# First full version of a Macaron block (half-FFN, Mamba mixer, half-FFN) in hand-synchronised Bass, with a two-thread instruction scheduler and split float32r matmuls

A Trainium2 kernel in raw Bass, reviewed for correctness before it was run.

## The reference

~~~python
import numpy as np
import jax
import jax.numpy as jnp
def _softmax(x, axis=-1):
    return jax.nn.softmax(x, axis=axis)
def _gelu(x):
    return jax.nn.gelu(x, approximate=True)
def _silu(x):
    return jax.nn.silu(x)
def _sigmoid(x):
    return jax.nn.sigmoid(x)
def _layernorm(x, axis=-1, eps=1e-05):
    m = jnp.mean(x, axis=axis, keepdims=True)
    v = jnp.var(x, axis=axis, keepdims=True)
    return (x - m) / jnp.sqrt(v + eps)
def _scatter_add(tgt, idx, src, axis=0):
    return tgt.at[idx].add(src)
def _segment_sum(src, seg, n):
    return jax.ops.segment_sum(src, seg, n)
kernel_name = 'mk_macaron_d1_jaxref_r4_0ed17a'
def setup_inputs(seed: int=0):
    np.random.seed(seed)
    _w = jnp.asarray
    def _L0_attn_setup():
        import jax, jax.numpy as jnp
        from jax import lax
        import numpy as np
        EPS = 1e-05
        def _rms(v, w):
            return v * lax.rsqrt(jnp.mean(v * v, axis=-1, keepdims=True) + EPS) * w
        def _selective_scan(u, delta, A, Bm, Cm, D, gate):
            Bsz, I, L = u.shape
            N = A.shape[1]
            def step(s, inp):
                u_t, d_t, B_t, C_t = inp
                dA = jnp.exp(d_t[..., None] * A)
                dBu = d_t[..., None] * B_t[:, None, :] * u_t[..., None]
                s = dA * s + dBu
                y = jnp.einsum('bin,bn->bi', s, C_t)
                return (s, y)
            xs = (u.transpose(2, 0, 1), delta.transpose(2, 0, 1), Bm.transpose(1, 0, 2), Cm.transpose(1, 0, 2))
            s0 = jnp.zeros((Bsz, I, N), u.dtype)
            _, ys = lax.scan(step, s0, xs)
            y = ys.transpose(1, 2, 0) + D[:, None] * u
            return y * jax.nn.silu(gate)
        key = jax.random.key(seed)
        ks = jax.random.split(key, 13)
        H, I, N, K, R = (512, 1024, 16, 4, 128)
        B, L = (2, 512)
        sc = lambda d: 1.0 / np.sqrt(d)
        return {'x': jax.random.normal(ks[0], (B, L, H), jnp.float32), 'W_in': jax.random.normal(ks[1], (2 * I, H), jnp.float32) * sc(H), 'conv_w': jax.random.normal(ks[2], (I, K), jnp.float32) * sc(K), 'conv_b': jax.random.normal(ks[3], (I,), jnp.float32) * 0.01, 'Wx': jax.random.normal(ks[4], (R + 2 * N, I), jnp.float32) * sc(I), 'dt_ln_w': jnp.ones((R,), jnp.float32), 'b_ln_w': jnp.ones((N,), jnp.float32), 'c_ln_w': jnp.ones((N,), jnp.float32), 'Wdt': jax.random.normal(ks[5], (I, R), jnp.float32) * sc(R), 'dt_bias': jax.random.normal(ks[6], (I,), jnp.float32) * 0.1 - 4.0, 'A': -jax.random.uniform(ks[7], (I, N), jnp.float32, 0.5, 16.0), 'D': jnp.ones((I,), jnp.float32), 'Wout': jax.random.normal(ks[8], (H, I), jnp.float32) * sc(I)}
    _L0_attn_in = _L0_attn_setup()
    def _L0_ffn_setup():
        import jax, jax.numpy as jnp
        import numpy as np
        HIDDEN = 512
        INTER = 1408
        B, S = (2, 512)
        def _ternary(key, shape):
            return jax.random.randint(key, shape, -1, 2).astype(jnp.float32)
        key = jax.random.key(seed)
        ks = jax.random.split(key, 7)
        x = jax.random.normal(ks[0], (B, S, HIDDEN), dtype=jnp.float32)
        gate_w = _ternary(ks[1], (INTER, HIDDEN))
        up_w = _ternary(ks[2], (INTER, HIDDEN))
        down_w = _ternary(ks[3], (HIDDEN, INTER))
        gate_s = jax.random.uniform(ks[4], (INTER,), minval=0.01, maxval=0.1, dtype=jnp.float32)
        up_s = jax.random.uniform(ks[5], (INTER,), minval=0.01, maxval=0.1, dtype=jnp.float32)
        down_s = jax.random.uniform(ks[6], (HIDDEN,), minval=0.01, maxval=0.1, dtype=jnp.float32)
        return {'x': x, 'gate_w': gate_w, 'up_w': up_w, 'down_w': down_w, 'gate_s': gate_s, 'up_s': up_s, 'down_s': down_s}
    _L0_ffn_in = _L0_ffn_setup()
    _d = {'L0_attn_x': _L0_attn_in['x'], 'L0_attn_W_in': _L0_attn_in['W_in'], 'L0_attn_conv_w': _L0_attn_in['conv_w'], 'L0_attn_conv_b': _L0_attn_in['conv_b'], 'L0_attn_Wx': _L0_attn_in['Wx'], 'L0_attn_dt_ln_w': _L0_attn_in['dt_ln_w'], 'L0_attn_b_ln_w': _L0_attn_in['b_ln_w'], 'L0_attn_c_ln_w': _L0_attn_in['c_ln_w'], 'L0_attn_Wdt': _L0_attn_in['Wdt'], 'L0_attn_dt_bias': _L0_attn_in['dt_bias'], 'L0_attn_A': _L0_attn_in['A'], 'L0_attn_D': _L0_attn_in['D'], 'L0_attn_Wout': _L0_attn_in['Wout'], 'L0_ffn_gate_w': _L0_ffn_in['gate_w'], 'L0_ffn_up_w': _L0_ffn_in['up_w'], 'L0_ffn_down_w': _L0_ffn_in['down_w'], 'L0_ffn_gate_s': _L0_ffn_in['gate_s'], 'L0_ffn_up_s': _L0_ffn_in['up_s'], 'L0_ffn_down_s': _L0_ffn_in['down_s']}
    _x0 = _d['L0_attn_x']
    _d['L0_attn_x'] = jax.random.normal(jax.random.fold_in(jax.random.key(seed), 1), (4, 1024, 512), dtype=_x0.dtype)
    del _x0
    return _d
def reference(L0_attn_x, L0_attn_W_in, L0_attn_conv_w, L0_attn_conv_b, L0_attn_Wx, L0_attn_dt_ln_w, L0_attn_b_ln_w, L0_attn_c_ln_w, L0_attn_Wdt, L0_attn_dt_bias, L0_attn_A, L0_attn_D, L0_attn_Wout, L0_ffn_gate_w, L0_ffn_up_w, L0_ffn_down_w, L0_ffn_gate_s, L0_ffn_up_s, L0_ffn_down_s):
    def _L0_attn_ref(x, W_in, conv_w, conv_b, Wx, dt_ln_w, b_ln_w, c_ln_w, Wdt, dt_bias, A, D, Wout):
        import jax, jax.numpy as jnp
        from jax import lax
        import numpy as np
        EPS = 1e-05
        def _rms(v, w):
            return v * lax.rsqrt(jnp.mean(v * v, axis=-1, keepdims=True) + EPS) * w
        def _selective_scan(u, delta, A, Bm, Cm, D, gate):
            Bsz, I, L = u.shape
            N = A.shape[1]
            def step(s, inp):
                u_t, d_t, B_t, C_t = inp
                dA = jnp.exp(d_t[..., None] * A)
                dBu = d_t[..., None] * B_t[:, None, :] * u_t[..., None]
                s = dA * s + dBu
                y = jnp.einsum('bin,bn->bi', s, C_t)
                return (s, y)
            xs = (u.transpose(2, 0, 1), delta.transpose(2, 0, 1), Bm.transpose(1, 0, 2), Cm.transpose(1, 0, 2))
            s0 = jnp.zeros((Bsz, I, N), u.dtype)
            _, ys = lax.scan(step, s0, xs)
            y = ys.transpose(1, 2, 0) + D[:, None] * u
            return y * jax.nn.silu(gate)
        proj = jnp.einsum('blh,oh->bol', x, W_in)
        h, gate = jnp.split(proj, 2, axis=1)
        I = h.shape[1]
        K = conv_w.shape[1]
        conv = lax.conv_general_dilated(h, conv_w[:, None, :], window_strides=(1,), padding=[(K - 1, 0)], dimension_numbers=('NCH', 'OIH', 'NCH'), feature_group_count=I)
        h = jax.nn.silu(conv + conv_b[None, :, None])
        ssm_p = jnp.einsum('bil,oi->blo', h, Wx)
        R = Wdt.shape[1]
        N = A.shape[1]
        ts, Bm, Cm = jnp.split(ssm_p, [R, R + N], axis=-1)
        ts = _rms(ts, dt_ln_w)
        Bm = _rms(Bm, b_ln_w)
        Cm = _rms(Cm, c_ln_w)
        dt = jnp.einsum('blr,ir->bil', ts, Wdt)
        delta = jax.nn.softplus(dt + dt_bias[None, :, None])
        y = _selective_scan(h, delta, A, Bm, Cm, D, gate)
        return jnp.einsum('bil,hi->blh', y, Wout)
    def _L0_ffn_ref(x, gate_w, up_w, down_w, gate_s, up_s, down_s):
        import jax, jax.numpy as jnp
        import numpy as np
        HIDDEN = 512
        INTER = 1408
        B, S = (2, 512)
        def _ternary(key, shape):
            return jax.random.randint(key, shape, -1, 2).astype(jnp.float32)
        b, s, h = x.shape
        xf = x.reshape(b * s, h)
        g = jnp.einsum('th,ih->ti', xf, gate_w) * gate_s
        u = jnp.einsum('th,ih->ti', xf, up_w) * up_s
        hdn = jax.nn.silu(g) * u
        out = jnp.einsum('ti,hi->th', hdn, down_w) * down_s
        return out.reshape(b, s, -1)
    x = L0_attn_x
    x = x + 0.5 * _L0_ffn_ref(_layernorm(x, axis=-1), L0_ffn_gate_w, L0_ffn_up_w, L0_ffn_down_w, L0_ffn_gate_s, L0_ffn_up_s, L0_ffn_down_s)
    x = x + _L0_attn_ref(_layernorm(x, axis=-1), L0_attn_W_in, L0_attn_conv_w, L0_attn_conv_b, L0_attn_Wx, L0_attn_dt_ln_w, L0_attn_b_ln_w, L0_attn_c_ln_w, L0_attn_Wdt, L0_attn_dt_bias, L0_attn_A, L0_attn_D, L0_attn_Wout)
    x = x + 0.5 * _L0_ffn_ref(_layernorm(x, axis=-1), L0_ffn_gate_w, L0_ffn_up_w, L0_ffn_down_w, L0_ffn_gate_s, L0_ffn_up_s, L0_ffn_down_s)
    return x
_drawn_inputs = setup_inputs
def setup_inputs(seed=0):
    import zlib
    import numpy as np
    out = dict(_drawn_inputs(seed))
    spreads = {'L0_attn_dt_ln_w': (1.0, 0.6),
     'L0_attn_b_ln_w': (1.0, 0.6),
     'L0_attn_c_ln_w': (1.0, 0.6),
     'L0_attn_D': (1.0, 0.2)}
    factors = {'L0_attn_conv_b': 8.0, 'L0_attn_dt_bias': 49.936, 'L0_attn_Wx': 8.0, 'L0_attn_Wdt': 8.0}
    for name, (base, spread) in spreads.items():
        noise = np.random.default_rng([zlib.crc32(name.encode()), seed]).standard_normal(out[name].shape)
        drawn = base * np.exp(spread * noise) if base else spread * noise
        out[name] = jnp.asarray(drawn.astype(out[name].dtype))
    for name, factor in factors.items():
        out[name] = (out[name] * factor).astype(out[name].dtype)
    return out
~~~

## The kernel

A first version; none has passed the check yet.

The kernel runs layernorm and half-FFN, a selective-scan mixer, and a second half-FFN over 4096 tokens in eight chunks of 512. Matmuls use float32r operands split into a high and a low part, with three products accumulated in PSUM. A main thread (projections, FFNs, norms) and a scan thread are recorded separately. They are merged per engine by time keys, so the scan of one chunk overlaps the dense work of its neighbours. Counters give each operation a completion token, and `play` emits the waits and increments.

~~~python
from contextlib import ExitStack
import numpy as np
import concourse.bass as bass
from concourse import mybir
P = 128
TC = 512
NCH = 8
H = 512
NI = 8
N = 16
J = 11
R = 128
HALO = 3
SLOTS = 4
GU, DN, WIN, WO = 0, 2 * J, 2 * J + 12, 2 * J + 28
NPIECE = 2 * J + 12 + 16 + 8
EPS = 1e-5
F32 = mybir.dt.float32
F32R = mybir.dt.float32r
ALU = mybir.AluOpType
ACT = mybir.ActivationFunctionType
C_GS, C_US, C_DS, C_CW, C_CB, C_DTB, C_D, C_A = 0, 11, 22, 26, 58, 66, 74, 82
C_TLN = 210
NCONST = 211
class Queue:
    def __init__(self):
        self.items = []
    def add(self, key, waits, fn, sem):
        self.items.append((key, len(self.items), waits, fn, sem))
    def flush(self, out):
        self.items.sort(key=lambda x: (x[0], x[1]))
        out.extend(self.items)
        self.items = []
class Counter:
    def __init__(self, handle):
        self.handle = handle
        self.n = 0
    def up(self, by):
        self.n += by
        return (self, self.n)
class Thread:
    def __init__(self, queues, counters):
        self.q = queues
        self.c = counters
        self.now = 0.0
    def op(self, eng, fn, *waits, key=None):
        done = self.c[eng].up(1)
        self.q[eng].add(self.now if key is None else key, waits, fn, (self.c[eng], 1))
        return done
    def quiet(self, eng, fn, *waits, key=None):
        self.q[eng].add(self.now if key is None else key, waits, fn, None)
    def dma(self, counter, out, in_, *waits, key=None):
        done = counter.up(16)
        self.q["sp"].add(self.now if key is None else key, waits,
                         lambda e: e.dma_start(out, in_), (counter, 16))
        return done
def play(eng, items):
    passed = {}
    for _, _, waits, fn, sem in items:
        for w in waits:
            if w is None:
                continue
            counter, value = w
            if passed.get(id(counter), 0) < value:
                passed[id(counter)] = value
                eng.wait_ge(counter.handle, value)
        ins = fn(eng)
        if sem is not None:
            ins.then_inc(sem[0].handle, sem[1])
def macaron(nc, x_in, wp_in, wx_in, wdt_in, const_in, lnw_in, ident_in, out):
    ctx = ExitStack()
    with ctx:
        def sb(name, shape, dt=F32):
            return ctx.enter_context(nc.sbuf_tensor(name, shape, dt))
        def counter(name):
            return Counter(ctx.enter_context(nc.semaphore(name)))
        def dram(name, shape, dt=F32):
            return nc.dram_tensor(name, shape, dt).ap()
        wsp = dram("wsp", [NPIECE, P, 2, 512])
        xn_d = [dram(f"xn{s}_d", [NCH * TC, H]) for s in range(3)]
        x2_d = dram("x2_d", [NCH * TC, H])
        x3_d = dram("x3_d", [NCH * TC, H])
        u_d = dram("u_d", [NCH, NI, P, TC])
        sg_d = dram("sg_d", [NCH, NI, P, TC])
        dl_d = dram("dl_d", [NCH, NI, P, TC])
        du_d = dram("du_d", [NCH, NI, P, TC])
        b_d = dram("b_d", [NCH, N, TC])
        y_d = dram("y_d", [NCH * TC, NI * P])
        wring = sb("wring", [P, SLOTS, 2, 512], F32R)
        wxs = sb("wxs", [P, 2, NI, R + 2 * N], F32R)
        wdts = sb("wdts", [P, 2, NI * P], F32R)
        xnb = sb("xnb", [P, 4, H])
        xT = sb("xT", [P, 2, 4, TC], F32R)
        act = sb("act", [P, 2, J, TC], F32R)
        th = sb("th", [P, 2, TC])
        aa = sb("aa", [P, 2, TC])
        hd = sb("hd", [P, 2, TC])
        tb = sb("tb", [P, 8, TC])
        hb = sb("hb", [P, 2, TC + 4])
        ssb = sb("ssb", [P, 4, R + 2 * N])
        ssq = sb("ssq", [P, 4, 3])
        rr = sb("rr", [P, 4, 3])
        bn = sb("bn", [P, 4, 32])
        bT = sb("bT", [P, P])
        st = sb("st", [P, 4, 6])
        mv = sb("mv", [P, 4, 2])
        ve = sb("ve", [P, 4])
        rs = sb("rs", [P, 4])
        mhalf = sb("mhalf", [P, 12])
        hsave = sb("hsave", [P, NI, 4])
        cst = sb("cst", [P, NCONST])
        csh = sb("csh", [P, 11 + 11 + 4 + 40])
        lnw = sb("lnw", [P, 2 * N])
        ident = sb("ident", [P, P])
        dls = sb("dls", [P, 4, TC])
        dus = sb("dus", [P, 4, TC])
        bring = sb("bring", [P, 3, TC])
        sbuf = sb("sbuf", [P, 3, 4, TC])
        acc = sb("acc", [P, 2, 4, 512])
        carry = sb("carry", [P, N, NI])
        cT = sb("cT", [P, 2, 4, N])
        pm = [ctx.enter_context(nc.psum_tensor(f"pm{i}", [P, 512], F32)) for i in range(2)]
        pa = [ctx.enter_context(nc.psum_tensor(f"pa{i}", [P, 512], F32)) for i in range(2)]
        pt = [ctx.enter_context(nc.psum_tensor(f"pt{i}", [P, 512], F32)) for i in range(4)]
        q = {e: Queue() for e in ("sp", "act", "dve", "pool", "pe")}
        done = {e: [] for e in q}
        M = Thread(q, {e: counter("m_" + e) for e in q})
        S = Thread(q, {e: counter("s_" + e) for e in q})
        def ld(name, n=1):
            return [counter(f"{name}{i}") for i in range(n)]
        l_const, l_w, l_wst = ld("l_const"), ld("l_w", SLOTS), ld("l_wst", 4)
        l_xn, l_x, st_x, st_xn = ld("l_xn")[0], ld("l_x")[0], ld("st_x")[0], ld("st_xn")[0]
        st_u, st_g, st_dl, l_u = ld("st_u", 2), ld("st_g", 2), ld("st_dl", 2), ld("l_u", 2)
        st_b, l_y, l_g = ld("st_b")[0], ld("l_y", 2), ld("l_g", 2)
        l_dl, l_du, l_b, st_y = ld("l_dl", 4), ld("l_du", 4), ld("l_b", 3), ld("st_y", 2)
        stores = []
        def col(i, n=1):
            return cst[:, i:i + n]
        H_GS, H_US, H_DS, H_CW, H_CB = 0, 11, 22, 26, 58
        hc = lambda i: csh[:, i:i + 1]
        c0 = l_const[0]
        for dst, src in ((cst[:, :], const_in), (ident[:, :], ident_in),
                         (lnw[:, :], lnw_in.broadcast_to([P, 2 * N]))):
            t_const = M.dma(c0, dst, src)
        t_half = M.op("pool", lambda e: e.memset(mhalf[:, :], -0.5))
        t_bn0 = M.op("pool", lambda e: e.memset(bn[:, :, :], 0.0))
        t_h1 = M.op("dve", lambda e: e.tensor_scalar(csh[:, 0:11], col(C_GS, 11), 0.5, None, ALU.mult), t_const)
        M.op("dve", lambda e: e.tensor_tensor(csh[:, 11:22], csh[:, 0:11], col(C_US, 11), ALU.mult), t_h1)
        t_csh = M.op("dve", lambda e: e.tensor_scalar(csh[:, 22:66], col(C_DS, 44), 0.5, None, ALU.mult))
        stage_w = tb[:, :, :].rearrange("p a b -> p (a b)")
        t_wx = M.dma(c0, stage_w[:, 0:NI * 160], wx_in)
        t_wd = M.dma(c0, stage_w[:, 2048:3072], wdt_in)
        t_wd2 = M.op("dve", lambda e: e.tensor_scalar(stage_w[:, 2048:3072], stage_w[:, 2048:3072],
                                                      col(C_TLN), None, ALU.mult), t_wd)
        wxv = wxs[:, :, :, :].rearrange("p a k n -> p a (k n)")
        t_a = M.op("act", lambda e: e.activation(wxv[:, 0, :], stage_w[:, 0:NI * 160], ACT.Copy), t_wd)
        t_b = M.op("act", lambda e: e.activation(wdts[:, 0, :], stage_w[:, 2048:3072], ACT.Copy), t_wd2)
        M.op("dve", lambda e: e.tensor_tensor(wxv[:, 1, :], stage_w[:, 0:NI * 160], wxv[:, 0, :],
                                              ALU.subtract), t_a)
        t_wsplit = M.op("dve", lambda e: e.tensor_tensor(wdts[:, 1, :], stage_w[:, 2048:3072],
                                                         wdts[:, 0, :], ALU.subtract), t_b)
        raw = [sbuf[:, 0, r, :] for r in range(4)]
        t_raw_free, t_slot_free, piece_ready = [None] * 4, [None] * SLOTS, {}
        l_raw = ld("l_raw", 4)
        st_p = ld("st_p", SLOTS)
        split_done = [None] * NPIECE
        for n in range(NPIECE):
            r, s = n % 4, n % SLOTS
            def load(n=n, r=r):
                return M.dma(l_raw[r], raw[r], wp_in[n], t_raw_free[r])
            if n < 3:
                split_done[n] = load()
            if n + 3 < NPIECE:
                r3 = (n + 3) % 4
                split_done[n + 3] = M.dma(l_raw[r3], raw[r3], wp_in[n + 3], t_raw_free[r3])
            t_ld = split_done[n]
            t_hi = M.op("act", lambda e, r=r, s=s: e.activation(wring[:, s, 0, :], raw[r], ACT.Copy),
                        t_ld, t_slot_free[s])
            t_lo = M.op("dve", lambda e, r=r, s=s: e.tensor_tensor(
                wring[:, s, 1, :], raw[r], wring[:, s, 0, :], ALU.subtract), t_hi)
            t_raw_free[r] = t_lo
            t_slot_free[s] = M.dma(st_p[s], wsp[n], wring[:, s, :, :].bitcast(F32), t_lo)
            piece_ready[n] = t_slot_free[s]
        t_setup_tail = list(t_raw_free)
        plan = []
        ring_pos = [0, 0]
        ring_tok = {}
        def ring_load():
            k = ring_pos[0]
            if k < len(plan):
                ring_pos[0] += 1
                s = k % SLOTS
                ring_tok[k] = M.dma(l_w[s], wring[:, s, :, :].bitcast(F32), wsp[plan[k]], t_slot_free[s],
                                    piece_ready[plan[k]])
        def piece(n):
            k = ring_pos[1]
            assert plan[k] == n, (k, plan[k], n)
            while ring_pos[0] < min(k + SLOTS, len(plan)):
                if ring_pos[0] >= SLOTS and ring_pos[0] - SLOTS >= k:
                    break
                ring_load()
            ring_pos[1] += 1
            return k % SLOTS, ring_tok[k]
        def release(slot, tok):
            t_slot_free[slot] = tok
        bank_n = [0]
        bank_free = [(), ()]
        def bank():
            b = bank_n[0] % 2
            bank_n[0] += 1
            return b, bank_free[b]
        PARTS = ((0, 0), (0, 1), (1, 0))
        def mm(b, lhs, rhs, nk, n, waits, last):
            total = 3 * nk
            i = 0
            for pw, px in PARTS:
                for k in range(nk):
                    i += 1
                    f = lambda e, pw=pw, px=px, k=k, first=(i == 1), end=(i == total): e.matmul(
                        pm[b][:, 0:n], lhs(pw, k), rhs(px, k), start=first, stop=end)
                    if i == total:
                        t = M.op("pe", f)
                    else:
                        M.quiet("pe", f, *(waits if i == 1 else ()))
                    M.now += n / 2400.0
            return t
        def turn(b, blocks, waits):
            for i, (dst, src) in enumerate(blocks):
                f = lambda e, dst=dst, src=src: e.matmul(dst, src, ident[:, :], is_transpose=True,
                                                         start=True, stop=True)
                w = (t_const,) + tuple(waits) if i == 0 else ()
                if i == len(blocks) - 1:
                    t = M.op("pe", f, *w)
                else:
                    M.quiet("pe", f, *w)
                M.now += 0.107
            return t
        free = {}
        def freed(name):
            return free.get(name, ())
        def split(b_or_src, hi, lo, t_src, hi_eng="act", lo_eng="dve", waits=()):
            t_hi = M.op(hi_eng, lambda e: e.activation(hi, b_or_src, ACT.Copy), t_src, *waits)
            t_lo = M.op(lo_eng, lambda e: e.tensor_tensor(lo, b_or_src, hi, ALU.subtract), t_hi)
            return t_hi, t_lo
        def load_xn(s, c, ready):
            src = xn_d[s][c * TC:(c + 1) * TC, :].rearrange("(t p) h -> p t h", p=P)
            return M.dma(l_xn, xnb[:, :, :], src, *freed("xnb"), *ready)
        def make_xT(t_in):
            toks = []
            for k in range(4):
                b, w = bank()
                t = turn(b, [(pm[b][:, t * P:(t + 1) * P], xnb[:, t, k * P:(k + 1) * P])
                             for t in range(4)], (t_in, *w))
                t_hi, t_lo = split(pm[b][:, :], xT[:, 0, k, :], xT[:, 1, k, :], t, waits=freed("xT"))
                bank_free[b] = (t_hi, t_lo)
                toks += [t_hi, t_lo]
            free["xnb"] = (t,)
            return tuple(toks[-2:])
        ln_out = {}
        x_ready = {}
        def stats(tt, t_x):
            t = M.op("dve", lambda e: e.bn_stats(st[:, tt, :], tb[:, 4 + tt, :]), t_x)
            return M.op("dve", lambda e: e.bn_aggr(mv[:, tt, :], st[:, tt, :]), t)
        def normalise(s, c, t_mv):
            t = M.op("dve", lambda e: e.tensor_scalar(ve[:, :], mv[:, :, 1], EPS, None, ALU.add), t_mv)
            t = M.op("pool", lambda e: e.tensor_tensor(rs[:, :], ve[:, :], mhalf[:, 0:4], ALU.pow), t, t_half)
            for tt in range(4):
                t_xn = M.op("dve", lambda e, tt=tt: e.tensor_scalar(
                    tb[:, tt, :], tb[:, 4 + tt, :], mv[:, tt, 0:1], rs[:, tt:tt + 1],
                    ALU.subtract, ALU.mult), t, *freed("tb0"))
            dst = xn_d[s][c * TC:(c + 1) * TC, :].rearrange("(t p) h -> p t h", p=P)
            ln_out[s, c] = M.dma(st_xn, dst, tb[:, 0:4, :], t_xn)
            free["tb0"] = (ln_out[s, c],)
            free["tb4"] = free.get("tb4", ()) + (t_xn,)
        def pre_norm(c):
            t = M.dma(l_x, tb[:, 4:8, :], x_in[c * TC:(c + 1) * TC, :].rearrange("(t p) h -> p t h", p=P),
                      *freed("tb4"))
            for tt in range(4):
                t_mv = stats(tt, t)
            free["tb4"] = ()
            normalise(0, c, t_mv)
        def tail(nk, first_piece, scale, t_act, x_src, x_dst, s, c, last_out=False):
            t_x = M.dma(l_x, tb[:, 4:8, :], x_src[c * TC:(c + 1) * TC, :].rearrange("(t p) h -> p t h", p=P),
                        *freed("tb4"), *x_ready.get((id(x_src), c), ()))
            kp = [k for k in (4, 4, 3) if k][:(nk + 3) // 4] if nk == 11 else [4] * (nk // 4)
            n_piece = first_piece
            for ht in range(4):
                b, w = bank()
                i, done_mm = 0, 3 * nk
                base = 0
                for kk in kp:
                    slot, t_w = piece(n_piece)
                    n_piece += 1
                    for pw, px in PARTS:
                        for k in range(kk):
                            i += 1
                            f = lambda e, pw=pw, px=px, k=k, base=base, slot=slot, first=(i == 1), end=(i == done_mm): e.matmul(
                                pm[b][:, :], wring[:, slot, pw, k * P:(k + 1) * P], act[:, px, base + k, :],
                                start=first, stop=end)
                            ws = ((t_w,) if (pw, px, k) == (0, 0, 0) else ()) + (
                                (*w, *t_act) if i == 1 else ())
                            if (pw, px) == (1, 0) and k == kk - 1:
                                t = M.op("pe", f, *ws)
                            else:
                                M.quiet("pe", f, *ws)
                            M.now += 0.213
                    release(slot, t)
                    base += kk
                if isinstance(scale, float):
                    fn = lambda e, ht=ht, b=b: e.activation(tb[:, ht, :], pm[b][:, :], ACT.Copy, scale=scale)
                else:
                    fn = lambda e, ht=ht, b=b: e.activation(tb[:, ht, :], pm[b][:, :], ACT.Copy,
                                                            scale=hc(scale + ht))
                t_o = M.op("act", fn, t, t_csh, *freed("tb0"))
                bank_free[b] = (t_o,)
            free["act"] = (t,)
            for tt in range(4):
                b, w = bank()
                t = turn(b, [(pm[b][:, ht * P:(ht + 1) * P], tb[:, ht, tt * P:(tt + 1) * P])
                             for ht in range(4)], (t_o, *w))
                t_r = M.op("dve", lambda e, b=b, tt=tt: e.tensor_tensor(
                    tb[:, 4 + tt, :], pm[b][:, :], tb[:, 4 + tt, :], ALU.add), t, t_x)
                bank_free[b] = (t_r,)
                if not last_out:
                    t_mv = stats(tt, t_r)
            free["tb0"] = (t,)
            t_s = M.dma(st_x, x_dst[c * TC:(c + 1) * TC, :].rearrange("(t p) h -> p t h", p=P),
                        tb[:, 4:8, :], t_r)
            x_ready[id(x_dst), c] = (t_s,)
            free["tb4"] = (t_s,)
            if last_out:
                stores.append(t_s)
            else:
                normalise(s, c, t_mv)
        def ffn(first, c):
            s_in, s_out = (0, 1) if first else (2, None)
            t_xT = make_xT(xn_tok.pop((s_in, c)))
            prefetch()
            for j in range(J):
                r = j % 2
                slot, t_w = piece(GU + 2 * j)
                b, w = bank()
                t = mm(b, lambda p, k: wring[:, slot, p, k * P:(k + 1) * P], lambda p, k: xT[:, p, k, :],
                       4, TC, (t_w, *w, *(t_xT if j == 0 else ())), None) if False else gemm(b, slot, t_w, w, t_xT)
                t_th = M.op("act", lambda e, b=b, r=r, j=j: e.activation(
                    th[:, r, :], pm[b][:, :], ACT.Tanh, scale=hc(H_GS + j)), t, t_csh, *freed(("th", r)))
                t_a = M.op("dve", lambda e, b=b, r=r: e.scalar_tensor_tensor(
                    aa[:, r, :], th[:, r, :], 1.0, pm[b][:, :], ALU.add, ALU.mult), t_th, *freed(("aa", r)))
                free["th", r] = (t_a,)
                bank_free[b] = (t_a,)
                slot, t_w = piece(GU + 2 * j + 1)
                b, w = bank()
                t = gemm(b, slot, t_w, w, t_xT)
                t_h = M.op("dve", lambda e, b=b, r=r, j=j: e.scalar_tensor_tensor(
                    hd[:, r, :], aa[:, r, :], hc(H_US + j), pm[b][:, :], ALU.mult, ALU.mult),
                    t, t_a, *freed(("hd", r)))
                free["aa", r] = (t_h,)
                bank_free[b] = (t_h,)
                t_hi, t_lo = split(hd[:, r, :], act[:, 0, j, :], act[:, 1, j, :], t_h, waits=freed("act"))
                free["hd", r] = (t_hi, t_lo)
            free["xT"] = (t,)
            if first:
                tail(J, DN, H_DS, (t_hi, t_lo), x_in, x2_d, 1, c)
            else:
                tail(J, DN, H_DS, (t_hi, t_lo), x3_d, out, None, c, last_out=True)
        def gemm(b, slot, t_w, w, t_xT):
            t = mm(b, lambda p, k: wring[:, slot, p, k * P:(k + 1) * P], lambda p, k: xT[:, p, k, :],
                   4, TC, (t_w, *w, *t_xT), None)
            release(slot, t)
            return t
        scan_ready = {}
        post_ready = {}
        def prep(c):
            even = c % 2 == 0
            t_xT = make_xT(xn_tok.pop((1, c)))
            prefetch()
            u_tok = []
            for i in range(NI):
                r = i % 2
                slot, t_w = piece(WIN + i)
                b, w = bank()
                t = gemm(b, slot, t_w, w, t_xT)
                t_h = M.op("act", lambda e, b=b, r=r: e.activation(
                    hb[:, r, HALO:HALO + TC], pm[b][:, :], ACT.Copy), t, *freed(("hb", r)))
                bank_free[b] = (t_h,)
                if even:
                    t_halo = M.op("dve", lambda e, r=r: e.memset(hb[:, r, 0:HALO], 0.0), *freed(("hb", r)))
                    t_sv = M.op("dve", lambda e, r=r, i=i: e.tensor_copy(
                        hsave[:, i, 0:HALO], hb[:, r, TC:TC + HALO]), t_h)
                else:
                    t_halo = M.op("dve", lambda e, r=r, i=i: e.tensor_copy(
                        hb[:, r, 0:HALO], hsave[:, i, 0:HALO]), t_h, hs_tok[i])
                    t_sv = t_halo
                hs_tok[i] = t_sv
                cw = lambda k, i=i: hc(H_CW + 4 * i + k)
                t_c = M.op("dve", lambda e, r=r, i=i, cw=cw: e.tensor_scalar(
                    aa[:, r, :], hb[:, r, 0:TC], cw(0), hc(H_CB + i), ALU.mult, ALU.add),
                    t_h, t_halo, t_csh, *freed(("aa", r)))
                for k in range(1, 4):
                    t_c = M.op("dve", lambda e, r=r, k=k, cw=cw: e.scalar_tensor_tensor(
                        aa[:, r, :], hb[:, r, k:k + TC], cw(k), aa[:, r, :], ALU.mult, ALU.add), t_c)
                free["hb", r] = (t_c,)
                t_th = M.op("act", lambda e, r=r: e.activation(th[:, r, :], aa[:, r, :], ACT.Tanh),
                            t_c, *freed(("th", r)))
                t_u = M.op("dve", lambda e, r=r: e.scalar_tensor_tensor(
                    hd[:, r, :], th[:, r, :], 1.0, aa[:, r, :], ALU.add, ALU.mult), t_th, *freed(("hd", r)))
                free["th", r] = (t_u,)
                free["aa", r] = (t_u,)
                t_hi, t_lo = split(hd[:, r, :], act[:, 0, i, :], act[:, 1, i, :], t_u, waits=freed("act"))
                t_st = M.dma(st_u[r], u_d[c, i], hd[:, r, :], t_u)
                u_tok.append(t_st)
                free["hd", r] = (t_hi, t_lo, t_st)
            sq_junk = tb[:, 4, 0:R]
            for tt in range(4):
                b, w = bank()
                t = mm(b, lambda p, k, tt=tt: act[:, p, k, tt * P:(tt + 1) * P],
                       lambda p, k: wxs[:, p, k, :], NI, R + 2 * N, (*w, t_hi, t_lo, t_wsplit), None)
                t_s = M.op("act", lambda e, b=b, tt=tt: e.activation(
                    ssb[:, tt, :], pm[b][:, 0:R + 2 * N], ACT.Copy), t, *freed("ssb"))
                for a, (lo, hi_) in enumerate(((0, R), (R, R + N), (R + N, R + 2 * N))):
                    t_q = M.op("act", lambda e, b=b, tt=tt, a=a, lo=lo, hi_=hi_: e.activation(
                        tb[:, 4, P * a:P * a + hi_ - lo], pm[b][:, lo:hi_], ACT.Square,
                        accum_out=ssq[:, tt, a:a + 1]),
                        t_s, *(freed("tb4") if tt == 0 else (t_q,)))
                bank_free[b] = (t_q,)
            free["act"] = (t,)
            t1 = M.op("dve", lambda e: e.tensor_scalar(rr[:, :, 0:1], ssq[:, :, 0:1], 1.0 / R, EPS,
                                                       ALU.mult, ALU.add), t_q)
            t2 = M.op("dve", lambda e: e.tensor_scalar(rr[:, :, 1:3], ssq[:, :, 1:3], 1.0 / N, EPS,
                                                       ALU.mult, ALU.add))
            t_rr = M.op("pool", lambda e: e.tensor_tensor(
                rr[:, :, :].rearrange("p a b -> p (a b)"), rr[:, :, :].rearrange("p a b -> p (a b)"),
                mhalf[:, :], ALU.pow), t1, t2)
            tsn = tb[:, 5, :]
            for tt in range(4):
                t_ts = M.op("dve", lambda e, tt=tt: e.tensor_scalar(
                    tsn[:, tt * P:(tt + 1) * P], ssb[:, tt, 0:R], rr[:, tt, 0:1], None, ALU.mult), t_rr, *freed("tb4"))
                M.op("dve", lambda e, tt=tt: e.scalar_tensor_tensor(
                    bn[:, tt, 0:N], ssb[:, tt, R:R + N], rr[:, tt, 1:2], lnw[:, 0:N], ALU.mult, ALU.mult),
                    t_bn0, *freed("bn"))
                t_ct = M.op("dve", lambda e, tt=tt: e.scalar_tensor_tensor(
                    cT[:, c % 2, tt, :], ssb[:, tt, R + N:R + 2 * N], rr[:, tt, 2:3], lnw[:, N:2 * N],
                    ALU.mult, ALU.mult))
            free["ssb"] = (t_ct,)
            b, w = bank()
            t = turn(b, [(pm[b][:, tt * P:(tt + 1) * P], tsn[:, tt * P:(tt + 1) * P]) for tt in range(4)],
                     (t_ct, *w))
            t_hi, t_lo = split(pm[b][:, :], act[:, 0, NI, :], act[:, 1, NI, :], t, waits=freed("act"))
            bank_free[b] = (t_hi, t_lo)
            b, w = bank()
            t = turn(b, [(pm[b][:, 0:P], bn[:, :, :].rearrange("p a b -> p (a b)"))], w)
            free["bn"] = (t,)
            t_bt = M.op("act", lambda e, b=b: e.activation(bT[:, :], pm[b][:, 0:P], ACT.Copy),
                        t, *freed("bT"))
            bank_free[b] = (t_bt,)
            for tt in range(4):
                t_bs = M.dma(st_b, b_d[c, :, tt * P:(tt + 1) * P], bT[32 * tt:32 * tt + N, :], t_bt)
            free["bT"] = (t_bs,)
            g_tok = []
            for i in range(NI):
                r = i % 2
                slot, t_w = piece(WIN + NI + i)
                b, w = bank()
                t = gemm(b, slot, t_w, w, t_xT)
                t_th = M.op("act", lambda e, b=b, r=r: e.activation(th[:, r, :], pm[b][:, :], ACT.Tanh, scale=0.5),
                            t, *freed(("th", r)))
                t_g = M.op("dve", lambda e, b=b, r=r: e.scalar_tensor_tensor(
                    hd[:, r, :], th[:, r, :], 1.0, pm[b][:, :], ALU.add, ALU.mult), t_th, *freed(("hd", r)))
                free["th", r] = (t_g,)
                bank_free[b] = (t_g,)
                t_st = M.dma(st_g[r], sg_d[c, i], hd[:, r, :], t_g)
                g_tok.append(t_st)
                free["hd", r] = (t_st,)
            free["xT"] = (t,)
            d_tok = []
            first = freed("tb0") + freed("tb4")
            for i in range(NI):
                r = i % 2
                t_ul = M.dma(l_u[r], th[:, r, :], u_d[c, i], u_tok[i], *freed(("th", r)))
                b, w = bank()
                t = mm(b, lambda p, k, i=i: wdts[:, p, i * P:(i + 1) * P], lambda p, k: act[:, p, NI, :],
                       1, TC, (*w, t_hi, t_lo), None)
                E_, L_, W_, M_ = (tb[:, 4 * r + a, :] for a in range(4))
                bias = col(C_DTB + i)
                t_e = M.op("act", lambda e, b=b, E_=E_, bias=bias: e.activation(E_, pm[b][:, :], ACT.Abs, bias=bias),
                           t, *freed(("tb", r)), *(first if i < 2 else ()), t_ct)
                t_m = M.op("act", lambda e, b=b, M_=M_, bias=bias: e.activation(M_, pm[b][:, :], ACT.Relu, bias=bias), t)
                bank_free[b] = (t_m,)
                t_e = M.op("act", lambda e, E_=E_: e.activation(E_, E_, ACT.Exp, scale=-1.0), t_e)
                t_w1 = M.op("act", lambda e, E_=E_, W_=W_: e.activation(W_, E_, ACT.Identity, bias=1.0), t_e)
                t_l = M.op("act", lambda e, E_=E_, L_=L_: e.activation(L_, E_, ACT.Ln, bias=1.0), t_e)
                t_q = M.op("dve", lambda e, E_=E_, W_=W_: e.scalar_tensor_tensor(
                    W_, W_, 1.0, E_, ALU.subtract, ALU.subtract), t_w1)
                t_q = M.op("dve", lambda e, L_=L_, W_=W_: e.tensor_tensor(L_, L_, W_, ALU.subtract), t_q, t_l)
                t_d = M.op("dve", lambda e, L_=L_, M_=M_, r=r: e.tensor_tensor(
                    aa[:, r, :], M_, L_, ALU.add), t_q, *freed(("aa", r)))
                free["tb", r] = (t_d,)
                t_du = M.op("pool", lambda e, r=r: e.tensor_tensor(
                    hd[:, r, :], aa[:, r, :], th[:, r, :], ALU.mult), t_d, t_ul, *freed(("hd", r)))
                free["th", r] = (t_du,)
                t_s1 = M.dma(st_dl[r], dl_d[c, i], aa[:, r, :], t_d)
                t_s2 = M.dma(st_u[r], du_d[c, i], hd[:, r, :], t_du)
                free["aa", r] = (t_s1, t_du)
                free["hd", r] = (t_s2,)
                d_tok.append((t_s1, t_s2))
            free["act"] = free["act"] + (t,)
            free["tb0"] = free["tb4"] = freed(("tb", 0)) + freed(("tb", 1)) + (t_q,)
            scan_ready[c] = (d_tok, t_bs, t_ct)
            post_ready[c] = (u_tok, g_tok)
        def post(c):
            u_tok, g_tok = post_ready[c]
            y_tok = y_ready[c]
            for i in range(NI):
                r = i % 2
                w0 = freed("tb0") if i < 2 else ()
                ysl = tb[:, r, :].rearrange("p (t n) -> p t n", t=4)
                t_y = M.dma(l_y[r], ysl, y_d[c * TC:(c + 1) * TC, i * P:(i + 1) * P].rearrange(
                    "(t p) n -> p t n", p=P), y_tok[i // 4], *w0, *freed(("yb", r)))
                t_u = M.dma(l_u[r], th[:, r, :], u_d[c, i], u_tok[i], *freed(("th", r)))
                t_g = M.dma(l_g[r], aa[:, r, :], sg_d[c, i], g_tok[i], *freed(("aa", r)))
                b, w = bank()
                t = turn(b, [(pm[b][:, tt * P:(tt + 1) * P], ysl[:, tt, :]) for tt in range(4)], (t_y, *w))
                free["yb", r] = (t,)
                tmp = tb[:, 2 + r, :]
                t_m = M.op("dve", lambda e, b=b, r=r, i=i, tmp=tmp: e.scalar_tensor_tensor(
                    tmp, th[:, r, :], col(C_D + i), pm[b][:, :], ALU.mult, ALU.add), t, t_u, *w0)
                bank_free[b] = (t_m,)
                free["th", r] = (t_m,)
                t_h = M.op("dve", lambda e, r=r, tmp=tmp: e.tensor_tensor(
                    hd[:, r, :], tmp, aa[:, r, :], ALU.mult), t_m, t_g, *freed(("hd", r)))
                free["aa", r] = (t_h,)
                t_hi, t_lo = split(hd[:, r, :], act[:, 0, i, :], act[:, 1, i, :], t_h, waits=freed("act"))
                free["hd", r] = (t_hi, t_lo)
            free["tb0"] = freed("tb0") + (t, t_h)
            free["yb", 0] = free["yb", 1] = ()
            tail(NI, WO, 0.5, (t_hi, t_lo), x2_d, x3_d, 2, c)
        y_ready = {}
        sfree = {}
        bload = {}
        def sf(name):
            return sfree.get(name, ())
        hist = {"g": 0}
        PEND = []
        def scan(c, period):
            d_tok, t_b, t_ct = scan_ready[c]
            second = c % 2 == 1
            G0 = 0.0
            dl_tok, du_tok = {}, {}
            def load_d(ig, k, key):
                i = 4 * ig + k
                dl_tok[ig, k] = S.dma(l_dl[k], dls[:, k, :], dl_d[c, i], d_tok[i][0], *sf(("dl", k)), key=key)
            def load_u(ig, k, key):
                i = 4 * ig + k
                du_tok[ig, k] = S.dma(l_du[k], dus[:, k, :], du_d[c, i], d_tok[i][1], *sf("du"), key=key)
            def load_b(g, key):
                n = g % N
                s = (hist["g"] + g) % 3
                bload[g] = S.dma(l_b[s], bring[:, s, :], b_d[c, n:n + 1, :].broadcast_to([P, TC]),
                                 t_b, *sf(("b", s)), key=key)
            for k in range(4):
                load_d(0, k, 0.0)
                load_u(0, k, 0.0)
            load_b(0, 0.0)
            load_b(1, 0.0)
            def weigh(ig, n, g, toks, key):
                for tt in range(4):
                    kk = key + 0.11 * tt * period
                    a = acc[:, ig, tt, :]
                    if n == 0:
                        f = lambda e, tt=tt, a=a: e.tensor_scalar(a, pt[tt][:, :], cT[:, c % 2, tt, 0:1],
                                                                  None, ALU.mult)
                        w = sf(("acc", ig))
                    else:
                        f = lambda e, tt=tt, a=a: e.scalar_tensor_tensor(
                            a, pt[tt][:, :], cT[:, c % 2, tt, n:n + 1], a, ALU.mult, ALU.add)
                        w = sf(("accw", ig, tt))
                    t = S.op("dve", f, toks[tt], t_ct, *w, key=kk)
                    sfree["accw", ig, tt] = (t,)
                    sfree["pt", tt] = (t,)
                if n == N - 1:
                    t_s = S.dma(st_y[ig], y_d[c * TC:(c + 1) * TC, ig * 512:(ig + 1) * 512].rearrange(
                        "(t p) n -> p t n", p=P), acc[:, ig, :, :], t, key=key + 0.45 * period)
                    sfree["acc", ig] = (t_s,)
                    y_ready.setdefault(c, []).append(t_s)
            pending = None
            for g in range(2 * N):
                ig, n = g // N, g % N
                base = (g + G0) * period
                s3 = (hist["g"] + g) % 3
                if g + 2 < 2 * N:
                    load_b(g + 2, base)
                t_p = S.op("pool", lambda e, s3=s3: e.tensor_tensor(
                    sbuf[:, s3, :, :], dus[:, :, :], bring[:, s3:s3 + 1, :].broadcast_to([P, 4, TC]), ALU.mult),
                    bload[g], *[du_tok[ig, k] for k in range(4)], *sf(("sb", s3)), key=base)
                sfree["b", s3] = (t_p,)
                if n == N - 1:
                    sfree["du"] = (t_p,)
                    if ig == 0:
                        for k in range(4):
                            load_u(1, k, base + 0.1 * period)
                for k in range(4):
                    i = 4 * ig + k
                    kb = base + 0.11 * k * period
                    pb = k % 2
                    t_e = S.op("act", lambda e, k=k, i=i, pb=pb, n=n: e.activation(
                        pa[pb][:, :], dls[:, k, :], ACT.Exp, scale=col(C_A + i * N + n)),
                        dl_tok[ig, k], *sf(("pa", pb)), key=kb)
                    if n == N - 1:
                        sfree["dl", k] = (t_e,)
                        if ig == 0:
                            load_d(1, k, kb)
                    init = carry[:, n, i:i + 1] if second else 0.0
                    d = sbuf[:, s3, k, :]
                    t_sc = S.op("dve", lambda e, d=d, pb=pb, init=init: e.tensor_tensor_scan(
                        d, pa[pb][:, :], d, init, ALU.mult, ALU.add), t_e, t_p,
                        *(sf("carry") if second else ()), key=kb)
                    sfree["pa", pb] = (t_sc,)
                frees = ()
                if not second:
                    t_c = S.op("act", lambda e, s3=s3, ig=ig, n=n: e.activation(
                        carry[:, n, 4 * ig:4 * ig + 4], sbuf[:, s3, :, TC - 1], ACT.Copy),
                        t_sc, *sf("carry_rd"), key=base + 0.5 * period)
                    sfree["carry"] = (t_c,)
                    frees = (t_c,)
                else:
                    sfree["carry_rd"] = (t_sc,)
                if pending is not None:
                    weigh(*pending, key=base + 0.5 * period)
                toks = []
                for tt in range(4):
                    kt = base + (0.5 + 0.11 * (tt + 1)) * period
                    for k in range(4):
                        f = lambda e, tt=tt, k=k, s3=s3: e.matmul(
                            pt[tt][:, k * P:(k + 1) * P], sbuf[:, s3, k, tt * P:(tt + 1) * P], ident[:, :],
                            is_transpose=True, start=True, stop=True)
                        w = (t_sc, *sf(("pt", tt))) if k == 0 else ()
                        if k == 3:
                            toks.append(S.op("pe", f, *w, key=kt))
                        else:
                            S.quiet("pe", f, *w, key=kt)
                sfree["sb", s3] = (toks[-1], *frees)
                pending = (ig, n, g, toks)
            weigh(*pending, key=(2 * N + G0) * period)
            hist["g"] += 2 * N
        hs_tok = [None] * NI
        xn_tok = {}
        order = []
        steps = []
        for s in range(-1, NCH + 1):
            m = []
            if s == -1:
                m += [("ffn1", 0), ("ffn1", 1), ("prep", 0)]
            else:
                if s - 1 >= 0 and s - 1 < NCH:
                    m.append(("post", s - 1))
                if s + 1 < NCH:
                    m.append(("prep", s + 1))
                if s - 1 >= 0 and s - 1 < NCH:
                    m.append(("ffn2", s - 1))
                if s + 2 < NCH and s >= 0:
                    m.append(("ffn1", s + 2))
            steps.append((s, m))
            order += m
        for kind, c in order:
            if kind[:3] == "ffn":
                plan.extend(range(GU, GU + 2 * J))
                plan.extend(range(DN, DN + 12))
            elif kind == "prep":
                plan.extend(range(WIN, WIN + 16))
            else:
                plan.extend(range(WO, WO + 8))
        at = [0]
        want = [(dict(ffn1=0, prep=1, ffn2=2)[k], c) for k, c in order if k != "post"]
        def prefetch():
            at[0] += 1
            if at[0] < len(want) and want[at[0]] in ln_out:
                xn_tok[want[at[0]]] = load_xn(*want[at[0]], (ln_out[want[at[0]]],))
        def need_xn(key):
            if key not in xn_tok:
                xn_tok[key] = load_xn(*key, (ln_out[key],))
        for c in range(NCH):
            pre_norm(c)
        free["raw"] = tuple(t_setup_tail)
        for sname in range(3):
            sfree["sb", sname] = tuple(t_setup_tail)
        def flush():
            for e in q:
                q[e].flush(done[e])
        flush()
        stage = dict(ffn1=lambda c: ffn(True, c), ffn2=lambda c: ffn(False, c), prep=prep, post=post)
        for s, m in steps:
            M.now = 0.0
            for kind, c in m:
                if kind != "post":
                    need_xn((dict(ffn1=0, prep=1, ffn2=2)[kind], c))
                stage[kind](c)
            if 0 <= s < NCH:
                scan(s, max(M.now, 170.0) / (2 * N + 1.5))
            flush()
        block = ctx.enter_context(nc.Block())
        @block.sync
        def _(e):
            play(e, done["sp"])
            for cn, v in stores:
                e.wait_ge(cn.handle, v)
        @block.scalar
        def _(e):
            play(e, done["act"])
        @block.vector
        def _(e):
            play(e, done["dve"])
        @block.gpsimd
        def _(e):
            play(e, done["pool"])
        @block.tensor
        def _(e):
            play(e, done["pe"])
def _cols(v, n):
    return np.ascontiguousarray(np.asarray(v).reshape(n, P).T)
def _pieces(w, rows, kk):
    return np.asarray(w).reshape(rows, P, kk, P).transpose(0, 3, 2, 1).reshape(rows, P, kk * P)
def kernel(**inputs):
    import concourse.bacc as bacc
    from concourse.bass_utils import run_bass_kernel_spmd
    a = {k.replace("L0_attn_", "").replace("L0_ffn_", ""): np.asarray(v) for k, v in inputs.items()}
    x = np.ascontiguousarray(a["x"].reshape(NCH * TC, H))
    wp = np.zeros((NPIECE, P, 512), np.float32)
    wp[GU:GU + 2 * J:2] = _pieces(a["gate_w"], J, 4)
    wp[GU + 1:GU + 2 * J:2] = _pieces(a["up_w"], J, 4)
    dn = _pieces(a["down_w"], 4, J)
    for i, (lo, hi) in enumerate(((0, 4), (4, 8), (8, 11))):
        wp[DN + i:DN + 12:3, :, 0:(hi - lo) * P] = dn[:, :, lo * P:hi * P]
    wp[WIN:WIN + 16] = _pieces(a["W_in"], 16, 4)
    wo = _pieces(a["Wout"], 4, NI)
    for i in range(2):
        wp[WO + i:WO + 8:2] = wo[:, :, i * 512:(i + 1) * 512]
    wx = np.ascontiguousarray(a["Wx"].reshape(R + 2 * N, NI, P).transpose(2, 1, 0).reshape(P, NI * (R + 2 * N)))
    wdt = np.ascontiguousarray(a["Wdt"].T)
    const = np.concatenate([
        _cols(a["gate_s"], J), _cols(a["up_s"], J), _cols(a["down_s"], 4),
        a["conv_w"].reshape(NI, P, 4).transpose(1, 0, 2).reshape(P, 32), _cols(a["conv_b"], NI),
        _cols(a["dt_bias"], NI), _cols(a["D"], NI),
        a["A"].reshape(NI, P, N).transpose(1, 0, 2).reshape(P, NI * N), _cols(a["dt_ln_w"], 1)], axis=1)
    lnw = np.concatenate([a["b_ln_w"], a["c_ln_w"]])[None, :]
    arrays = {"x_in": x, "wp_in": wp, "wx_in": wx, "wdt_in": wdt,
              "const_in": np.ascontiguousarray(const), "lnw_in": np.ascontiguousarray(lnw),
              "ident_in": np.eye(P, dtype=np.float32)}
    nc = bacc.Bacc("TRN2", target_bir_lowering=False, num_devices=1)
    args = [nc.dram_tensor(k, v.shape, mybir.dt.from_np(v.dtype), kind="ExternalInput").ap()
            for k, v in arrays.items()]
    out = nc.dram_tensor("out", [NCH * TC, H], F32, kind="ExternalOutput").ap()
    macaron(nc, *args, out)
    r = run_bass_kernel_spmd(nc, [arrays], core_ids=[0])
    return np.asarray(r.results[0]["out"]).reshape(4, 1024, H)
~~~

## The check

The check is the build for the chip, then a run in the instruction-level simulator with its race detector on. The run must end, and the outputs must be finite and agree with the reference within bounds. The ways it can end:

A. it passes
B. a data race: two accesses to the same memory (SBUF, PSUM or DRAM) that nothing orders, a PSUM bank conflict among them
C. a semaphore race: a wait that different increments can meet, or an increment or clear that is not ordered with a wait and can change what the wait sees
D. deadlock or hang: instructions wait on each other for ever, whether the build finds the cycle, the simulator stops, or the run times out
E. NaN or inf turns up in an output or on the way
F. wrong values: finite, but they differ from the reference by more than the check allows
G. a read of memory that was never written or still holds another tile's data, or an access out of bounds
H. the build refuses the kernel: no space, an operand or instruction that the hardware rules do not allow, or a check of the builder such as low-precision accumulation
I. the chip stops the program with an error

## The review, before the run

**Space.** The SBUF tensors add up to about 207,500 bytes per partition, under the roughly 208 KiB usable. PSUM takes 2 + 2 + 4 tiles of one bank each, exactly eight. About sixty semaphores are used.

**Merge order and deadlock.** Within a step `M.now` never decreases, and every scan key is at least as large as the keys it depends on. Examples are exp/scan at `base + 0.11k`, weigh at 0.5–0.83 and transposes at 0.61–0.94. Within a step the two threads share no dependency, and ties put M first. No cycle is possible, and per-engine counts match the sorted order.

**Weight ring.** `piece(k)` loads up to k+3 into the slot that k−1 used, and `release` for k−1 has already run. `plan` matches the order of use. Reads of `wsp` wait on `piece_ready`. Safe.

**Staging in `tb`.** The first `pre_norm` load has no `tb4` token. SP has already waited on the piece-split DVE ops, which follow every reader of `stage_w`. Safe.

**Scan buffers.** `bring`, `sbuf`, `pa`, `pt`, `acc`, `carry` and `cT` parity all have a token or a transitive order. Safe.

**DMA counters.** Almost all keep their increments ordered: `l_raw`, `st_p`, `l_w`, `st_u`, `l_x`, `l_xn` and `st_x` have one transfer in flight. `st_b` has four, but it is waited for only at their full total.

The exception is `c0 = l_const[0]`. Const, ident and lnw bring it to 48, and that token becomes `t_const`. Then `t_wx = M.dma(c0, ...)` and `t_wd = M.dma(c0, ...)` go out on the same counter with no wait, bringing it to 80. All five are in flight together.

DVE's first instruction waits for 48 and reads `col(C_GS, 11)`; `turn` on PE also waits for 48 before reading `ident`. Any three of the five transfers, or a mix of partial completions, can meet that wait. The Trainium skill's page "DMA: Bandwidth & Descriptors" says that completion is not FIFO per issuing engine, and that two DMAs in flight on one semaphore can satisfy a wait meant for the first. `t_a` and `t_wd2` wait for 80 and are sound. This is the first cross-engine wait DVE executes.

**Closures.** Lambdas run in `play`, after all tracing. Nearly all bind loop variables by default argument. In `tail`, the matmul lambda binds `pw, px, k, base, slot, first, end` but not `b`, and it calls `e.matmul(pm[b][:, :], ...)`.

`tail` calls `bank()` eight times (four `ht`, four `tt`). If the first gives b0, the last gives 1−b0, and every down-projection matmul writes `pm[1-b0]`. The evacuations do bind `b=b`.

For the first FFN b0 = 0, after 4 + 22 bank turns:
- ht=0 writes pm1 while ACT evacuates stale pm0.
- ht=1 writes pm1 and ACT reads pm1.
- ht=2 waits only for `bank_free[0]`, the ht=0 evacuation, then writes pm1 while ACT may still be reading ht=1 from it.

That is an unordered PE write against an ACT read of one PSUM bank, and the values are wrong as well. It comes long after the constant loads.

**Numerics.** The tanh form of silu, the halved scales, the conv halo and the corrected softplus agree with the reference. `dt_bias` near −200 makes delta underflow to zero in both. No NaN source was found.

**Uninitialised reads.** The `bn` padding is memset, the `hb` halo is written, and the short down piece is padded with zeros. Stale pm0 has been written before.

**Build rules.** No DVE op takes two PSUM inputs, GpSimd never touches PSUM, and DMAs bitcast float32r to float32. Loading float32r tiles through a float32 view, and Copy with a pointer scale, leave some doubt.

**Least trust:** the shared constant-load counter, which comes first in time, then the unbound `b` in `tail`. If the detector treats DMAs of one queue as ordered, the second fault is what shows.

Chances: A 1%, B 37%, C 46%, D 2%, E 1%, F 3%, G 1%, H 8%, I 1%.

Forecast: C

## The result

The version failed with a semaphore race.

~~~text
SemaphoreRace: DVE (I-8761) waits for semaphore $110 l_const0 >= 48, which can be met by SP (I-52) (incremented it to 16), SP (I-53) (incremented it to 32), SP (I-54) (incremented it to 48) and also by SP (I-54) (incremented it to 48), SP (I-55) (incremented it to 64), SP (I-56) (incremented it to 80): on hardware the wait may pass after either.
~~~

## The repair

A later version passed the same check. Against the failing version:

~~~diff
--- before.py
+++ after.py
@@ -148,12 +148,12 @@
         M.op("dve", lambda e: e.tensor_tensor(csh[:, 11:22], csh[:, 0:11], col(C_US, 11), ALU.mult), t_h1)
         t_csh = M.op("dve", lambda e: e.tensor_scalar(csh[:, 22:66], col(C_DS, 44), 0.5, None, ALU.mult))
         stage_w = tb[:, :, :].rearrange("p a b -> p (a b)")
-        t_wx = M.dma(c0, stage_w[:, 0:NI * 160], wx_in)
-        t_wd = M.dma(c0, stage_w[:, 2048:3072], wdt_in)
+        t_wx = M.dma(ld("l_wx")[0], stage_w[:, 0:NI * 160], wx_in)
+        t_wd = M.dma(ld("l_wd")[0], stage_w[:, 2048:3072], wdt_in)
         t_wd2 = M.op("dve", lambda e: e.tensor_scalar(stage_w[:, 2048:3072], stage_w[:, 2048:3072],
                                                       col(C_TLN), None, ALU.mult), t_wd)
         wxv = wxs[:, :, :, :].rearrange("p a k n -> p a (k n)")
-        t_a = M.op("act", lambda e: e.activation(wxv[:, 0, :], stage_w[:, 0:NI * 160], ACT.Copy), t_wd)
+        t_a = M.op("act", lambda e: e.activation(wxv[:, 0, :], stage_w[:, 0:NI * 160], ACT.Copy), t_wx)
         t_b = M.op("act", lambda e: e.activation(wdts[:, 0, :], stage_w[:, 2048:3072], ACT.Copy), t_wd2)
         M.op("dve", lambda e: e.tensor_tensor(wxv[:, 1, :], stage_w[:, 0:NI * 160], wxv[:, 0, :],
                                               ALU.subtract), t_a)
@@ -294,7 +294,7 @@
                     for pw, px in PARTS:
                         for k in range(kk):
                             i += 1
-                            f = lambda e, pw=pw, px=px, k=k, base=base, slot=slot, first=(i == 1), end=(i == done_mm): e.matmul(
+                            f = lambda e, b=b, pw=pw, px=px, k=k, base=base, slot=slot, first=(i == 1), end=(i == done_mm): e.matmul(
                                 pm[b][:, :], wring[:, slot, pw, k * P:(k + 1) * P], act[:, px, base + k, :],
                                 start=first, stop=end)
                             ws = ((t_w,) if (pw, px, k) == (0, 0, 0) else ()) + (
@@ -340,8 +340,7 @@
                 r = j % 2
                 slot, t_w = piece(GU + 2 * j)
                 b, w = bank()
-                t = mm(b, lambda p, k: wring[:, slot, p, k * P:(k + 1) * P], lambda p, k: xT[:, p, k, :],
-                       4, TC, (t_w, *w, *(t_xT if j == 0 else ())), None) if False else gemm(b, slot, t_w, w, t_xT)
+                t = gemm(b, slot, t_w, w, t_xT)
                 t_th = M.op("act", lambda e, b=b, r=r, j=j: e.activation(
                     th[:, r, :], pm[b][:, :], ACT.Tanh, scale=hc(H_GS + j)), t, t_csh, *freed(("th", r)))
                 t_a = M.op("dve", lambda e, b=b, r=r: e.scalar_tensor_tensor(
~~~

## Which parts matter

Each of these was run through the same check:

- the repair without its part at lines 156 to 156 (from `t_a = M.op("act", lambda e: e.activation(wxv[:, 0, :], stage_w[:, 0:NI`) of the failing version: passed the check
- the repair without its part at lines 343 to 344 (from `t = mm(b, lambda p, k: wring[:, slot, p, k * P:(k + 1) * P], lambda p,`) of the failing version: passed the check
- only the part of the repair at lines 151 to 152 (from `t_wx = M.dma(c0, stage_w[:, 0:NI * 160], wx_in)`) of the failing version: failed with a data race ("PsumBankConflict: PSUM bank conflict (core 0): Activation READ(pm1) and the earlier PE WRITE(pm1) both use PSUM bank 1, partitions 0-31, and nothing orders them: the earlier instruction is PE instruction #349 and engine Activation is only synchronized with PE instructions through #346. Two engines may not access one 2048-byte PSUM bank within the same 32-partition quadrant at the same time, reads included and whether or not their bytes overlap (here partitions 0-127 on PE and 0-127 on Activation): the bank is one single-ported RAM per partition and the h")
- the repair without its part at lines 297 to 297 (from `f = lambda e, pw=pw, px=px, k=k, base=base, slot=slot, first=(i == 1),`) of the failing version: failed with a data race ("PsumBankConflict: PSUM bank conflict (core 0): Activation READ(pm1) and the earlier PE WRITE(pm1) both use PSUM bank 1, partitions 0-31, and nothing orders them: the earlier instruction is PE instruction #349 and engine Activation is only synchronized with PE instructions through #346. Two engines may not access one 2048-byte PSUM bank within the same 32-partition quadrant at the same time, reads included and whether or not their bytes overlap (here partitions 0-127 on PE and 0-127 on Activation): the bank is one single-ported RAM per partition and the h")
- only the part of the repair at lines 156 to 156 (from `t_a = M.op("act", lambda e: e.activation(wxv[:, 0, :], stage_w[:, 0:NI`) of the failing version: failed with a semaphore race, as before
- only the part of the repair at lines 297 to 297 (from `f = lambda e, pw=pw, px=px, k=k, base=base, slot=slot, first=(i == 1),`) of the failing version: failed with a semaphore race, as before

## Why

**The fault.** Five setup DMAs share one counter, `c0 = l_const[0]`. The first three load `cst`, `ident` and `lnw`. The last of them returns `t_const`, the token (c0, 48). Then two more go out with no wait between:

`t_wx = M.dma(c0, stage_w[:, 0:NI * 160], wx_in)`
`t_wd = M.dma(c0, stage_w[:, 2048:3072], wdt_in)`

`Thread.dma` adds 16 each time, so the five totals are 16, 32, 48, 64 and 80. These are the values the message gives for SP I-52 to I-56.

The first DVE operation builds `csh` from `col(C_GS, 11)` and waits for `t_const`. On the semaphore this is only "at least 48", and any three increments of 16 reach it. The message names two such sets: I-52, I-53, I-54, and I-54, I-55, I-56. The second set omits the `cst` load that DVE is about to read. Waits for 80 were sound, because 80 needs all five.

**Lines 151 to 152.** `wx` and `wdt` get counters of their own. Only three DMAs then increment `c0`, so 48 is its full total and cannot be reached without all three. This is a cure, not a silencing. With this part alone the semaphore race was gone and the next fault appeared. With only line 156 or only line 297 repaired, the semaphore race remained.

**Line 297: a second, separate fault.** The down-projection lambda in `tail` does not bind `b`, and `play` calls it after all tracing. In the first FFN, `make_xT` takes 4 bank turns and the gemms 22, so `ht=0` gets bank 0. The last `tt` turn leaves `b` at 1, so all four `ht` groups write `pm[1]`, while the evacuations bind `b=b` and alternate banks.

PE issues 16 transposes, then 22 × 12 = 264 matmuls, then 33 per `ht`. Counted from one, `ht=1` ends at #346 and #349 is the third matmul of `ht=2`. That group waits for `bank_free[0]`, the `ht=0` evacuation, and not for the ACT read of `pm1` that follows #346. These are the two numbers in the PsumBankConflict message. Binding `b=b` makes the writes follow the tokens. Without this part the check failed with that conflict. The evacuations of `ht=0` and `ht=2` would also have read the wrong bank, but no run with this fault got far enough to compare values.

**Lines 343 to 344.** The removed branch stood behind `if False`, so it never ran. The repair passed without this part.

**Line 156.** Once the counters are separate, a `t_a` waiting for `t_wd` names the wrong load, since ACT reads what `t_wx` brings. The repair nevertheless passed without this change, so it is not needed for the check. No semaphore wait in the code then names the counter of `t_wx`.

The DMA page named in the review suggests why this may be harmless. An increment lands only after every earlier write of its SDMA engine. A 128-partition transfer normally uses all 16 engines, so a complete `wdt` would imply a complete `wx`. Whether the checker reasons this way is not settled. That page names the completion semaphore as the ordering a kernel author has, so the wait on `t_wx` is still the right one to write.

**What remains open.** Lines 151 to 152 and 297 together, with neither of the other two parts, were not run.

## On a chip

Yes: the Trainium skill's page "DMA: Bandwidth & Descriptors" says that SDMA engines finish independently and that DMAs in flight on one semaphore can fill a wait meant for an earlier one, which on trn2 left partitions reading stale data. Here, if each load uses all 16 engines, ten engines that had finished all five loads would supply 50, more than the required 48, while six had not landed their share of `cst`, so `csh` could be built from stale scales with no error. This rests on the page and the code; no chip run is shown.

## The review in hindsight

The review was right in both letter and cause. The deciding step was comparing the counter's later use with the earlier token: const, ident and lnw reach 48, then `wx` and `wd` go out "on the same counter with no wait, bringing it to 80. All five are in flight together". From that it concluded that "any three of the five transfers, or a mix of partial completions, can meet that wait", and the message reports two such sets of three.

It also found the second fault, the unbound `b` in `tail`. It worked out that `ht=2` waits only for the `ht=0` evacuation while ACT may still be reading `pm1`. The run with only the semaphore repair stopped at that point, and #346 and #349 fall on the end of `ht=1` and the third matmul of `ht=2`.

The choice between C and B came down to which fault is met first and to whether the detector treats DMAs of one queue as ordered. The review settled the first by noting that the wait is the first cross-engine wait DVE executes, and named the second as its remaining doubt. No real flaw shows in that chain.

## What to carry to other kernels

For every counter that DMAs increment, list all transfers that can be in flight on it when a wait is reached. If they went out with no wait between, a wait for less than the count reached once all of them have landed can be met by the wrong ones, so wait for the full total, put a wait between them, or give separately awaited transfers separate semaphores. In code that records lambdas and plays them later, check that each one binds every loop variable it uses, bank indices above all, and that it agrees with the reader of the same bank. When one fault is found, keep looking: here repairing the first only uncovered the second.
